# A change to a kernel

A Trainium2 kernel in raw Bass. Each change is traced through the code before it is run; then its result is given, and at the end why.

## The inputs

From the reference program:

~~~python
kernel_name = 'mk_decoder_postln_d2_seqx_r8_a44d4e'
~~~

The reference program's inputs, by name, type and shape:

~~~text
x: float32 [32, 128, 128]
ctx_1024: float32 [32, 128, 128]
mask_BxS2_bk0: bool [32, 128]
mask_Bx1xSxS2_ik1: int32 [32, 1, 128, 128]
L0_attn_Wk: float32 [128, 128]
L0_attn_Wv: float32 [128, 128]
L0_attn_Wr: float32 [128, 128]
L0_attn_Wo: float32 [128, 128]
L0_attn_spatial_decay: float32 [128]
L0_attn_spatial_first: float32 [128]
L0_attn_mix_k: float32 [128]
L0_attn_mix_v: float32 [128]
L0_attn_mix_r: float32 [128]
L0_xattn_sa_wq: float32 [128, 1024]
L0_xattn_sa_wk: float32 [128, 1024]
L0_xattn_sa_wv: float32 [128, 1024]
L0_xattn_sa_wo: float32 [1024, 128]
L0_xattn_sa_bo: float32 [128]
L0_xattn_ca_wq: float32 [128, 1024]
L0_xattn_ca_wk: float32 [128, 1024]
L0_xattn_ca_wv: float32 [128, 1024]
L0_xattn_ca_wo: float32 [1024, 128]
L0_xattn_ca_bo: float32 [128]
L0_xattn_ln1_g: float32 [128]
L0_xattn_ln1_b: float32 [128]
L0_xattn_ln2_g: float32 [128]
L0_xattn_ln2_b: float32 [128]
L0_xattn_ln3_g: float32 [128]
L0_xattn_ln3_b: float32 [128]
L0_xattn_fc1_w: float32 [128, 512]
L0_xattn_fc1_b: float32 [512]
L0_xattn_fc2_w: float32 [512, 128]
L0_xattn_fc2_b: float32 [128]
L0_ffn_norm_weight: float32 [128]
L0_ffn_gate_w: float32 [8, 128]
L0_ffn_w1: float32 [8, 256, 128]
L0_ffn_b1: float32 [8, 256]
L0_ffn_w2: float32 [8, 128, 256]
L0_ffn_b2: float32 [8, 128]
L1_attn_Wq: float32 [128, 128]
L1_attn_bq: float32 [128]
L1_attn_Wk: float32 [128, 128]
L1_attn_bk: float32 [128]
L1_attn_Wv: float32 [128, 128]
L1_attn_bv: float32 [128]
L1_attn_Wo: float32 [128, 128]
L1_attn_bo: float32 [128]
L1_xattn_Wq: float32 [128, 128]
L1_xattn_bq: float32 [128]
L1_xattn_Wk: float32 [128, 128]
L1_xattn_bk: float32 [128]
L1_xattn_Wv: float32 [128, 128]
L1_xattn_bv: float32 [128]
L1_xattn_Wo: float32 [128, 128]
L1_ffn_gate_w: float32 [8, 128]
L1_ffn_w1: float32 [8, 128, 448]
L1_ffn_w2: float32 [8, 448, 128]
L1_ffn_w3: float32 [8, 128, 448]
~~~

## The kernel

This version passes the check below. Parts that the changes do not touch are left out, as marked.

~~~python
from contextlib import ExitStack
import concourse.bass as bass
from concourse import mybir
F32 = mybir.dt.float32
BF16 = mybir.dt.bfloat16
ALU = mybir.AluOpType
ACT = mybir.ActivationFunctionType
AX = mybir.AxisListType
B, T, D = 32, 128, 128
NB = 4
NIT = B // NB
W = NB * T
# ... lines 13 to 37 left out
def build(nc, ins, out):
    ctx = ExitStack()
    with ctx:
        def sb(name, shape, dt=F32):
            return ctx.enter_context(nc.sbuf_tensor(name, shape, dt))
        def sem(name):
            return ctx.enter_context(nc.semaphore(name))
        bank = [ctx.enter_context(nc.psum_tensor(f"bank{i}", [128, BANK], F32)) for i in range(8)]
        X = sb("X", [128, B, D])
        C = sb("C", [128, B, D])
        H = sb("H", [128, B, D])
        X4 = X[:].rearrange("p (i b) d -> p i (b d)", b=NB)
# ... lines 50 to 58 left out
        half = sb("half", [128, NB])
# ... lines 60 to 64 left out
        rows = {}
        for name, n in (("sa_bo", D), ("ca_bo", D), ("ln1_g", D), ("ln1_b", D), ("ln2_g", D), ("ln2_b", D),
                        ("ln3_g", D), ("ln3_b", D), ("fc2_b", D), ("norm_w", D), ("l1_bqkv", 3 * D),
                        ("l1_bo", D), ("l1x_bv", D)):
            rows[name] = sb("row_" + name, [128, n])
        cols = {}
        for name, n in (("decay", 1), ("first", 1), ("mix_k", 1), ("mix_v", 1), ("mix_r", 1), ("fc1_b", FF // 128),
                        ("b1", E0 * HID // 128), ("l1x_bq", 1), ("l1x_bk", 1)):
            cols[name] = sb("col_" + name, [128, n])
# ... lines 74 to 76 left out
        w_l1x = wsmall[:, 8 * D:12 * D].rearrange("p (n o) -> p n o", n=4)
# ... lines 78 to 97 left out
        rstd = sb("rstd", [128, NB1])
# ... lines 99 to 105 left out
            def take(self, *shape, parts=128):
                n = 1
                for s in shape:
                    n *= s
                ap = work[0:parts, self.at:self.at + n]
                self.at += n
                assert self.at <= 18000, self.at
                if len(shape) > 1:
                    names = " ".join(f"a{i}" for i in range(len(shape)))
                    ap = ap.rearrange(f"p ({names}) -> p {names}", **{f"a{i}": s for i, s in enumerate(shape)})
                return ap
        loaded = {k: sem("loaded_" + k) for k in ("consts", "x", "rwkv", "mix", "ctx", "small", "attention", "ff", "mask", "rows",
# ... lines 118 to 125 left out
        class rk:
# ... lines 127 to 135 left out
            res_sum = signal("rk_res_sum", "dve")
            stats = signal("rk_stats", "dve")
            rstd = signal("rk_rstd", "pool")
            normed = signal("rk_normed", "dve")
        class at:
# ... lines 141 to 144 left out
            qk_sb = sem("at_qk_sb")
            v_ready = sem("at_v_ready")
            v_sb = sem("at_v_sb")
            scores = sem("at_scores")
# ... lines 149 to 154 left out
            heads_sb = sem("at_heads_sb")
            out_ready = sem("at_out_ready")
            xb_sb = sem("at_xb_sb")
            res_sum = sem("at_res_sum")
            stats = sem("at_stats")
            rstd = sem("at_rstd")
            normed = sem("at_normed")
            gained = sem("at_gained")
            affine = sem("at_affine")
        class ff:
# ... lines 165 to 170 left out
            res_sum = sem("ff_res_sum")
            stats = sem("ff_stats")
            rstd = sem("ff_rstd")
            normed = sem("ff_normed")
# ... lines 175 to 177 left out
        class g0:
            stats = sem("g0_stats")
            rstd = sem("g0_rstd")
# ... lines 181 to 188 left out
            cT = sem("g0_cT")
            cT_sb = sem("g0_cT_sb")
        class m0:
            bias = sem("m0_bias")
# ... lines 193 to 198 left out
            rstd = sem("m0_rstd")
        class l1:
# ... lines 201 to 207 left out
            qk = sem("l1_qk")
            turned_halves = sem("l1_turned_halves")
            kblk = sem("l1_kblk")
            scores = sem("l1_scores")
            maxes = sem("l1_maxes")
            probs = sem("l1_probs")
            recips = sem("l1_recips")
            probsT = sem("l1_probsT")
            probsT_act = sem("l1_probsT_act")
            probsT_dve = sem("l1_probsT_dve")
            pv = sem("l1_pv")
            heads_sb = sem("l1_heads_sb")
            v = sem("l1_v")
            v_sb = sem("l1_v_sb")
            out_ready = sem("l1_out_ready")
            xb_sb = sem("l1_xb_sb")
            res_sum = sem("l1_res_sum")
# ... lines 225 to 239 stand in the diff
            masked = sem("lx_masked")
            pv = sem("lx_pv")
            heads_sb = sem("lx_heads_sb")
# ... lines 243 to 249 stand in the diff
            xT_dve = sem("g1_xT_dve")
            logits = sem("g1_logits")
            shifted = sem("g1_shifted")
            exps = sem("g1_exps")
            chosen = sem("g1_chosen")
            counts = sem("g1_counts")
        class m1:
            zeroed = sem("m1_zeroed")
            onehot = sem("m1_onehot")
            combine = sem("m1_combine")
            disp = sem("m1_disp")
            combT = sem("m1_combT")
            up = sem("m1_up")
            silu = sem("m1_silu")
            hidden = sem("m1_hidden")
# ... lines 265 to 271 left out
            rstd = sem("m1_rstd")
            normed = sem("m1_normed")
# ... lines 274 to 276 left out
        def carry_wait(eng):
            if eng.engine == nc.gpsimd.engine:
                nc.gpsimd.tensor_tensor(carry[:, 0:1], carry[:, 1:2], carry[:, 1:2], ALU.add)
# ... lines 280 to 304 left out
        def inv_std(pool, stage, n, eps, source):
            nc.gpsimd.tensor_tensor(var[:, 0:n], source, eps, ALU.add)
            pool.drain()
            nc.gpsimd.tensor_tensor(rstd[:, 0:n], var[:, 0:n], half[:, 0:1].to_broadcast([128, n]), ALU.pow)\
                .then_inc(stage.rstd, 1)
        def normalize(dve, stage, dst, src, n):
            for b in range(n):
                last = nc.vector.tensor_scalar(dst[:, b, :], src[:, b, :], mv[:, b, 0:1], rstd[:, b:b + 1],
                                               ALU.subtract, ALU.mult)
            last.then_inc(stage.normed, 1)
        def row4(name):
            return rows[name][:, :].unsqueeze(1).to_broadcast([128, NB, D])
# ... lines 317 to 346 left out
        def rwkv_pe(pe):
# ... lines 348 to 360 left out
            def back(n, s):
                pe.wait_ge(rk.gated, done(n, 1, 1))
                pe.wait_ge(rk.res_sum, done(n, 1, 0))
# ... lines 364 to 368 left out
        def rwkv_act(act):
            def front(n, s):
# ... lines 371 to 381 left out
                nc.scalar.activation(flat(rk_eku[s]), bank[1 + 3 * s][:, :], ACT.Exp, bias=rk_u[:, 0:1])
                nc.scalar.activation(flat(rk_er[s]), bank[3 + 3 * s][:, :], ACT.Exp, scale=-1.0)\
# ... lines 384 to 387 left out
        def rwkv_dve(dve):
            def front(n, s):
                pass
            def back(n, s):
# ... lines 392 to 394 left out
                tt(rk_ekv[:, :, 1:T], rk_ek[s][:, :, 1:T], v[:, :, 0:T - 1], ALU.mult)
                nc.vector.tensor_tensor_scan(flat(rk_b), flat(rk_ew), flat(rk_ek[s]), 0.0, ALU.mult, ALU.add)
                tt(flat(rk_num), flat(rk_eku[s]), bank[2 + 3 * s][:, :], ALU.mult).then_inc(rk.kvr_used, 1)
                dve.drain()
                nc.vector.tensor_tensor_scan(flat(rk_a), flat(rk_ew), flat(rk_ekv), 0.0, ALU.mult, ALU.add)
                tt(flat(rk_b), flat(rk_b), flat(rk_eku[s]), ALU.add)
                dve.drain()
                tt(flat(rk_num), flat(rk_num), flat(rk_a), ALU.add)
                nc.vector.scalar_tensor_tensor(flat(rk_den), flat(rk_er[s]), 1.0, flat(rk_b), ALU.add, ALU.mult)
# ... lines 404 to 407 left out
                tt(flat(rk_z[s]), flat(rk_num), flat(rk_den), ALU.mult).then_inc(rk.gated, 1)
                dve.wait_ge(rk.y_ready, done(n, 1, 1))
                dve.wait_ge(rk.xT_ready, done(n, 1, 1))
                tt(res[:].rearrange("p b d -> p (b d)"), bank[7][:, :], X4[:, n, :], ALU.add)\
                    .then_inc(rk.res_sum, 1)
                dve.drain()
                norm_stats(dve, rk, res, NB)
                dve.wait_ge(rk.rstd, done(n, 1, 1))
# ... lines 416 to 436 left out
        def softmax_pe(pe, stage, n, scores, vaug, probs, probsT_sb, heads, headsT, wo, dh, wring, hook=None):
            nt = HEADS * dh // 128
            for step, g_s, g_t, g_v, b_ot, b_wo in steps():
                if g_s is not None:
                    pe.wait_ge(stage.probs, done(n, NG, g_s - 1))
                    scores(g_s)
                if b_ot is not None:
                    pe.wait_ge(stage.heads_sb, done(n, NG, (b_ot + 1) * GB))
# ... lines 445 to 464 left out
                if g_v is not None:
                    pe.wait_ge(stage.probsT_sb, done(n, NG, g_v + 1))
                    pe.wait_ge(stage.heads_sb, done(n, NG, g_v - 1))
# ... lines 468 to 484 left out
        def softmax_act(act, stage, n, nmax, probs, probsT_sb, hook=None):
            def exps(g):
                act.wait_ge(stage.maxes, done(n, NG, g + 1))
                act.wait_ge(stage.probsT, done(n, NG, g - 1))
                for h in range(GH):
                    last = nc.scalar.activation(probs[g % 2][:, h, :], bank[S_BANK + g % 2][:, h * T:(h + 1) * T],
                                                ACT.Exp, bias=nmax[:, g % 4, h:h + 1])
# ... lines 492 to 502 left out
        def softmax_dve(dve, stage, n, nmax, recip, heads, headsT, dh, out_per, xb_, hook=None):
            nt = HEADS * dh // 128
            used = 0
            for step, g_s, g_t, g_v, b_ot, b_wo in steps():
                if g_s is not None:
                    dve.wait_ge(stage.scores, done(n, NG, g_s + 1))
                    nc.vector.tensor_reduce(nmax[:, g_s % 4, :],
                                            bank[S_BANK + g_s % 2][:, :].rearrange("p (h t) -> p h t", h=GH),
                                            AX.X, ALU.max, negate=True).then_inc(stage.maxes, 1)
                if g_v is not None:
# ... lines 513 to 519 left out
                    nc.vector.tensor_tensor(
                        group_of(heads[(g_v // GB) % 2], g_v % GB, dh),
                        o[:, :, 0:dh], recip[:, g_v % 2, :].unsqueeze(2).to_broadcast([128, GH, dh]), ALU.mult)\
                        .then_inc(stage.heads_sb, 1)
# ... lines 524 to 531 left out
                if b_wo is not None:
# ... lines 533 to 535 left out
                    nc.vector.tensor_tensor(res[:, b_wo, :], bank[W_BANK + used % 2][:, 0:D],
                                            xb_[:, b_wo * D:(b_wo + 1) * D], ALU.add)\
# ... lines 538 to 561 left out
        def need(eng, s, count):
            if count > 0:
                eng.wait_ge(s, count)
# ... lines 565 to 570 left out
        def attention_pe(pe):
# ... lines 572 to 604 left out
            def score(u, pair):
# ... lines 606 to 618 left out
                last.then_inc(at.scores, 1)
# ... lines 620 to 687 left out
        def attention_act(act):
            def exps(u, g):
                act.wait_ge(at.maxes, 4 * u + g + 1)
                need(act, at.probsT, 4 * u - 4 + g + 1)
                for h in range(GH):
                    last = nc.scalar.activation(at_probs[:, g, h, :], bank[g][:, h * T:(h + 1) * T], ACT.Exp,
                                                bias=at_nmax[:, g, h:h + 1], accum_out=at_den[:, g, h:h + 1])
                last.then_inc(at.probs, 1)
            def project(step, place, u, piece):
                act.wait_ge(at.qk_ready, 4 * u + piece + 1)
                dst = (at_q, at_k)[piece // 2][u % 2][:, 4 * (piece % 2):4 * (piece % 2) + 4, :]
                if u >= 2:
                    act.wait_ge(at.scores, 2 * (u - 1))
                nc.scalar.activation(dst.rearrange("p t n -> p (t n)"), ring(step, place)[:, :], ACT.Copy,
                                     scale=DH0 ** -0.5 if piece < 2 else 1.0).then_inc(at.qk_sb, 1)
# ... lines 703 to 732 left out
        def attention_dve(dve):
            def heads(step, place, u, half):
                dve.wait_ge(at.pv, 2 * u + half + 1)
                need(dve, at.out_ready, u)
                nc.vector.tensor_copy(at_headsT[:, 4 * half:4 * half + 4, :].rearrange("p t n -> p (t n)"),
                                      ring(step, place)[:, :]).then_inc(at.heads_sb, 1)
            def greatest(u, g):
                dve.wait_ge(at.scores, 2 * u + g // 2 + 1)
                nc.vector.tensor_reduce(at_nmax[:, g, :], bank[g][:, :].rearrange("p (h t) -> p h t", h=GH),
                                        AX.X, ALU.max, negate=True).then_inc(at.maxes, 1)
            def scale(u, g):
# ... lines 744 to 749 left out
            def project(step, place, u):
                dve.wait_ge(at.qk_ready, 4 * u + 1)
                if u >= 2:
                    dve.wait_ge(at.scores, 2 * (u - 1))
                nc.vector.tensor_scalar(at_q[u % 2][:, 0:4, :].rearrange("p t n -> p (t n)"), ring(step, place)[:, :],
                                        DH0 ** -0.5, None, ALU.mult).then_inc(at.q_low_sb, 1)
            def value(step, place, u, j):
                dve.wait_ge(at.v_ready, 2 * u + j + 1)
                nc.vector.tensor_copy(at_v[u % 2][:, j * 512:(j + 1) * 512], ring(step, place)[:, :])\
                    .then_inc(at.v_sb, 1)
            for u in range(-2, UNITS + 1):
# ... lines 761 to 770 left out
                if old:
                    dve.wait_ge(at.out_ready, u)
                    dve.wait_ge(at.xb_sb, u)
                    nc.vector.tensor_tensor(at_res[s], ring(u, 2)[:, 0:D], at_xb[s], ALU.add).then_inc(at.res_sum, 1)
# ... lines 775 to 789 left out
                if old:
                    dve.wait_ge(at.rstd, u)
                    need(dve, at.gained, u - 2)
                    nc.vector.tensor_scalar(at_nrm[s], at_res[s], at_mv[s][:, 0:1], at_rstd[s][:, 0:1],
                                            ALU.subtract, ALU.mult).then_inc(at.normed, 1)
                if nxt:
                    value(u, 12, u + 1, 1)
        def attention_pool(pool):
# ... lines 798 to 806 left out
            for u in range(UNITS):
# ... lines 808 to 813 left out
                nc.gpsimd.tensor_tensor(at_rstd[s], at_var, half[:, 0:1], ALU.pow).then_inc(at.rstd, 1)
                pool.wait_ge(at.normed, u + 1)
                nc.gpsimd.tensor_tensor(at_nrm[s], at_nrm[s], rows[g][:, :], ALU.mult).then_inc(at.gained, 1)
                pool.drain()
                nc.gpsimd.tensor_tensor(H[:, b, :], at_nrm[s], rows[b_][:, :], ALU.add).then_inc(at.affine, 1)
# ... lines 819 to 893 left out
        def tail0_pe(pe):
# ... lines 895 to 920 left out
            def logits(g):
                pe.wait_ge(g0.tT_sb, g + 1)
                pe.wait_ge(ff.res_sum, min(g + 1, NIT - 1) + 1)
# ... lines 924 to 927 left out
            def shares_in(g):
# ... lines 929 to 931 left out
                last.then_inc(g0.cT, 1)
            def bias(g):
# ... lines 934 to 938 left out
                last.then_inc(m0.bias, 1)
# ... lines 940 to 982 left out
        def tail0_act(act):
# ... lines 984 to 987 left out
            def ff_gelu(g, t):
                act.wait_ge(ff.up, NFF * g + t + 1)
                need(act, ff.down, g - 1)
                nc.scalar.activation(ff_h[g % 2][:, t, :], bank[7 - t % 2][:, :], ACT.Gelu,
                                     bias=cols["fc1_b"][:, t:t + 1]).then_inc(ff.gelu, 1)
# ... lines 993 to 999 left out
            def shares_in(g):
                act.wait_ge(g0.cT, g + 1)
                need(act, m0.bias, g)
                nc.scalar.activation(m0_cT, bank[6][0:E0, :], ACT.Copy).then_inc(g0.cT_sb, 1)
            def gelu(n, e, t):
# ... lines 1005 to 1007 left out
                nc.scalar.activation(m0_h[e % 2][:, t, :], bank[k % 4][:, :], ACT.Gelu,
                                     bias=cols["b1"][:, e * NH0 + t:e * NH0 + t + 1]).then_inc(m0.gelu, 1)
# ... lines 1010 to 1029 left out
        def tail0_dve(dve):
            def init(n):
                dve.wait_ge(m0.bias, n + 1)
                nc.vector.scalar_tensor_tensor(flat4(m0_res[n % 2]), X4[:, n, :], 2.0, bank[7][:, :],
                                               ALU.mult, ALU.add).then_inc(m0.init, 1)
# ... lines 1035 to 1044 left out
            def finish(n):
                dve.wait_ge(m0.rstd, n + 1)
                scaled(m0_site, by4(X4[:, n, :]), m0_res[n % 2])
            def residual(g):
                dve.wait_ge(ff.down, g + 1)
                dve.wait_ge(ff.xb_sb, g + 1)
                nc.vector.tensor_tensor(flat4(ff_res), bank[7][:, :], flat4(ff_xb), ALU.add).then_inc(ff.res_sum, 1)
                dve.drain()
                measure(dve, ff_site, ff_res).then_inc(ff.stats, 1)
            def normal(g):
                dve.wait_ge(ff.rstd, g + 1)
                scaled(ff_site, ff_res, ff_res).then_inc(ff.normed, 1)
# ... lines 1057 to 1061 left out
            def outer_normal(g):
# ... lines 1063 to 1069 left out
                nc.vector.tensor_tensor(g0_sq, g0_sq, g0_site.mv[:, :, 1], ALU.add).then_inc(g0.stats, 1)
            def tokens(g):
                dve.wait_ge(g0.rstd, g + 1)
# ... lines 1073 to 1077 left out
            def choose(g):
# ... lines 1079 to 1083 left out
                nc.vector.tensor_tensor(g0_gap, g0_best[:, 1, :], g0_best[:, 0, :], ALU.subtract).then_inc(g0.gap, 1)
            def share(g):
# ... lines 1086 to 1096 left out
                nc.vector.tensor_tensor(combine0[g % 2], g0_hot[0], g0_hot[1], ALU.add).then_inc(g0.combine, 1)
# ... lines 1098 to 1133 left out
        def tail0_pool(pool):
            for n in range(-2, NIT + 1):
                first = n + 2 < NIT
                if first:
                    need(pool, ff.res_sum, n + 2)
                    nc.gpsimd.tensor_tensor(ff_xb, by4(H4[:, n + 2, :]), row4("fc2_b"), ALU.add).then_inc(ff.xb_sb, 1)
                if n >= 1:
                    pool.wait_ge(m0.stats, n)
                    root(pool, m0_site, m0_site.mv[:, :, 1], lneps).then_inc(m0.rstd, 1)
                if first:
                    pool.wait_ge(ff.stats, n + 3)
                    root(pool, ff_site, ff_site.mv[:, :, 1], lneps).then_inc(ff.rstd, 1)
                    pool.wait_ge(ff.normed, n + 3)
                    nc.gpsimd.tensor_tensor(ff_res, ff_res, row4("ln3_g"), ALU.mult)
                    pool.drain()
                    nc.gpsimd.tensor_tensor(ff_res, ff_res, row4("ln3_b"), ALU.add).then_inc(ff.affine, 1)
# ... lines 1150 to 1152 left out
                    root(pool, g0_site, g0_sq, rmseps).then_inc(g0.rstd, 1)
                pool.drain()
        r = Room()
        QUAD = 4
# ... lines 1157 to 1195 left out
        def attn1_pe(pe):
# ... lines 1197 to 1203 left out
            def tokens(t):
                need(pe, l1.v_sb, min(t, B - 1) + 1)
                need(pe, l1.res_sum, t - 1)
                need(pe, l1.xT_sb, min(t + 3, B))
                if t + 3 < B:
                    last = nc.tensor.transpose(bank[7][:, 0:T], X[:, t + 3, :], ident[:])
# ... lines 1210 to 1214 left out
            def project(b):
                xT = l1_xT[b % 3]
                pe.wait_ge(l1.xT_sb, b + 1)
                need(pe, l1.turned_halves, b)
                for k, w in enumerate((w_l1[:, 0:D], l1_wturned[:, 0, :], w_l1[:, D:2 * D], l1_wturned[:, 1, :])):
                    last = nc.tensor.matmul(bank[6][:, k * T:(k + 1) * T], w, xT, start=True, stop=True)
                last.then_inc(l1.qk, 1)
            def score(b, pair):
# ... lines 1223 to 1229 left out
                last.then_inc(l1.scores, 1)
# ... lines 1231 to 1236 left out
            def weigh(b):
# ... lines 1238 to 1241 left out
                pe.wait_ge(l1.v_sb, b + 1)
# ... lines 1243 to 1248 left out
            def output(t):
                if 1 <= t <= B:
                    pe.wait_ge(l1.heads_sb, t)
# ... lines 1252 to 1281 left out
        def attn1_act(act):
            def exps(b, g):
                act.wait_ge(l1.maxes, QUAD * b + g + 1)
                need(act, l1.probsT, QUAD * (b - 2) + g + 1)
                for h in range(QUAD):
                    last = nc.scalar.activation(l1_probs[b % 2][:, g, h, :], bank[g][:, h * T:(h + 1) * T], ACT.Exp,
                                                bias=l1_nmax[b % 2][:, g, h:h + 1],
# ... lines 1289 to 1315 left out
        def attn1_dve(dve):
            def greatest(b, g):
                dve.wait_ge(l1.scores, 2 * b + g // 2 + 1)
                nc.vector.tensor_reduce(l1_nmax[b % 2][:, g, :], bank[g][:, :].rearrange("p (h t) -> p h t", h=QUAD),
                                        AX.X, ALU.max, negate=True).then_inc(l1.maxes, 1)
# ... lines 1321 to 1329 left out
            def rope(b):
                dve.wait_ge(l1.qk, b + 1)
                need(dve, l1.kblk, b - 1)
                for k in range(4):
                    last = nc.vector.scalar_tensor_tensor(l1_half[b % 2][:, k // 2, k % 2, :],
                                                          bank[6][:, k * T:(k + 1) * T], l1_bias[:, k:k + 1],
                                                          l1_trig[:, k, :], ALU.add, ALU.mult)
                last.then_inc(l1.turned_halves, 1)
            def heads(b):
# ... lines 1339 to 1342 left out
                nc.vector.tensor_tensor(l1_headsT, bank[7][:, T:2 * T], l1_headsT, ALU.mult).then_inc(l1.heads_sb, 1)
            def values(b):
                dve.wait_ge(l1.v, b + 1)
                need(dve, l1.pv, b - 2)
                src, bias = (ap.rearrange("p (j s d) -> p s j d", j=QUAD, s=QUAD)
                             for ap in (bank[7][:, D:2 * D], rows["l1_bqkv"][:, 2 * D:3 * D]))
                nc.vector.tensor_tensor(l1_spots[b % 3], src, bias, ALU.add).then_inc(l1.v_sb, 1)
            def residual(b):
# ... lines 1351 to 1353 left out
                need(dve, l1.normed, b - 1)
                nc.vector.tensor_tensor(l1_res[b % 2], bank[7][:, 0:D], l1_xb[b % 2], ALU.add).then_inc(l1.res_sum, 1)
# ... lines 1356 to 1359 left out
            bias = rows["l1_bqkv"]
            halves = [ap.rearrange("p (h g d) -> p h g d", g=2, d=HD) for ap in
                      (bias[:, 0:D], bias[:, D:2 * D], l1_plain[:, 1, :], l1_plain[:, 3, :], l1_turn[:, 1, :])]
            cos_, sin_ = (ap[:, 0:HD].unsqueeze(1).to_broadcast([128, HEADS, HD]) for ap in (cosr, sinr))
            nc.vector.tensor_copy(l1_plain[:, 0, :], bias[:, 0:D])
            nc.vector.tensor_copy(l1_plain[:, 2, :], bias[:, D:2 * D])
            cos2 = l1_turn[:, 0, :].rearrange("p (h g d) -> p h g d", g=2, d=HD)
            for g in range(2):
# ... lines 1368 to 1370 left out
                last = nc.vector.tensor_scalar(halves[4][:, :, g, :], sin_, 1.0 if g else -1.0, None, ALU.mult)
            last.then_inc(l1.tables, 1)
            nc.vector.tensor_reduce(l1_slot, headmask[:, :].rearrange("p (i s) -> p s i", s=QUAD), AX.X, ALU.max)
# ... lines 1374 to 1376 left out
            for k in range(4):
                nc.vector.tensor_copy(l1_bias[:, k:k + 1], bank[4][:, k * T:k * T + 1])
                nc.vector.tensor_scalar(l1_trig[:, k, :], bank[5][:, (k % 2) * T:(k % 2 + 1) * T],
                                        DH1 ** -0.5 if k < 2 else 1.0, None, ALU.mult)
# ... lines 1381 to 1401 left out
        def attn1_pool(pool):
            def biased(b):
                need(pool, l1.res_sum, b - 1)
                nc.gpsimd.tensor_tensor(l1_xb[b % 2], X[:, b, :], rows["l1_bo"][:, :], ALU.add).then_inc(l1.xb_sb, 1)
            def keys(b):
                pool.wait_ge(l1.turned_halves, b + 1)
                need(pool, l1.scores, 2 * (b - 1))
                nc.gpsimd.tensor_tensor(l1_qk[b % 2], l1_half[b % 2][:, :, 0, :], l1_half[b % 2][:, :, 1, :], ALU.add)
                pool.drain()
                nc.gpsimd.tensor_tensor(l1_kblk[b % 2], l1_qk[b % 2][:, 1, :].unsqueeze(1).to_broadcast([128, QUAD, T]),
                                        l1_slot[:, :].unsqueeze(2).to_broadcast([128, QUAD, T]), ALU.mult)\
                    .then_inc(l1.kblk, 1)
            def inv(b):
                pool.wait_ge(l1.stats, b + 1)
                nc.gpsimd.tensor_tensor(l1_var, l1_mv[b % 2][:, 1:2], lneps[:, 0:1], ALU.add)
                pool.drain()
                nc.gpsimd.tensor_tensor(l1_rstd[b % 2], l1_var, half[:, 0:1], ALU.pow)
                pool.drain()
                nc.gpsimd.tensor_scalar(X[:, b, :], l1_res[b % 2], l1_mv[b % 2][:, 0:1], l1_rstd[b % 2][:, 0:1],
                                        ALU.subtract, ALU.mult).then_inc(l1.normed, 1)
            for t in range(-2, B + 1):
                if 0 <= t + 2 < B:
                    keys(t + 2)
# ... lines 1425 to 1427 left out
                    inv(t - 1)
            pool.drain()
        r = Room()
        QUADS = 4
        lx_xcm = [r.take(3, T) for _ in range(4)]
        lx_mi = [r.take(NB, T).bitcast(mybir.dt.int32) for _ in range(2)]
        lx_mf = [r.take(NB, T) for _ in range(2)]
        lx_q = [r.take(QUADS, T) for _ in range(2)]
        lx_k = [r.take(T) for _ in range(2)]
        lx_v = [r.take(QUADS, D) for _ in range(4)]
        lx_w = [r.take(QUADS, QUADS, T) for _ in range(2)]
        lx_headsT = r.take(D)
        lx_res = [r.take(D) for _ in range(2)]
        lx_stats = r.take(6)
        lx_mv = [r.take(2) for _ in range(2)]
# ... lines 1443 to 1449 stand in the diff
            def turn(b):
                pe.wait_ge(lx.mask_f, b // NB + 1)
                need(pe, lx.turned_sb, b)
                for k, src in enumerate((X[:, b, :], C[:, b, :], lx_mf[(b // NB) % 2][:, b % NB, :])):
                    last = nc.tensor.transpose(bank[4][:, k * T:(k + 1) * T], src, ident[:])
                last.then_inc(lx.turned, 1)
# ... lines 1456 to 1469 stand in the diff
                    last = nc.tensor.matmul(bank[i][:, :], lx_k[b % 2][p:p + 32, :],
                                            lx_q[b % 2][p:p + 32, :, :].rearrange("p s t -> p (s t)"),
                                            start=True, stop=True)
                last.then_inc(lx.scores, 1)
            def weigh(b):
# ... lines 1475 to 1480 stand in the diff
                                                lx_w[b % 2][:, j, s, :], start=(s == 0), stop=(s == QUADS - 1),
                                                skip_group_check=True)
# ... lines 1483 to 1489 stand in the diff
                if 0 <= t < B:
                    score(t)
                if t >= 1:
                    weigh(t - 1)
                if 0 <= t + 2 < B:
                    project(t + 2)
                if t + 3 < B:
# ... lines 1497 to 1511 stand in the diff
                nc.scalar.activation(lx_w[b % 2][:, i, :, :].rearrange("p s t -> p (s t)"), bank[i][:, :], ACT.Silu,
                                     scale=DH1 ** -0.5).then_inc(lx.silu, 1)
            def heads(b):
                act.wait_ge(lx.pv, b + 1)
                need(act, lx.out_ready, b)
                nc.scalar.activation(lx_headsT, bank[7][:, 0:T], ACT.Copy).then_inc(lx.heads_sb, 1)
            def turned(b):
                act.wait_ge(lx.turned, b + 1)
# ... lines 1520 to 1547 stand in the diff
                nc.vector.tensor_tensor(w, w, lx_xcm[b % 4][:, 2, :].unsqueeze(1).to_broadcast([128, QUADS, T]),
# ... lines 1549 to 1581 stand in the diff
        def attnx_pool(pool):
            def mask(n):
                pool.wait_ge((lx.mask_in_even, lx.mask_in_odd)[n % 2], 16 * (n // 2 + 1))
                need(pool, lx.turned, NB * (n - 1))
                nc.gpsimd.tensor_scalar(lx_mf[n % 2], lx_mi[n % 2], 0, 0, ALU.is_equal, ALU.is_equal)                    .then_inc(lx.mask_f, 1)
            mask(0)
            for b in range(B):
                if b % NB == 0 and b // NB + 1 < NIT:
                    mask(b // NB + 1)
# ... lines 1591 to 1598 stand in the diff
                sp.dma_start(lx_mi[n % 2], mask_dram[n]).then_inc((lx.mask_in_even, lx.mask_in_odd)[n % 2], 16)
        r = Room()
        g1_shifted = r.take(B, E1)
        g1_best = r.take(2, B)
        g1_eq = r.take(B, E1)
        g1_hot = [r.take(B, E1) for _ in range(2)]
        g1_top = r.take(B)
        g1_rest = r.take(B, E1)
        g1_max = r.take(B)
        g1_sum = r.take(B)
        g1_chosen = r.take(B * E1 // 2).bitcast(BF16)
        probs1 = r.take(B, E1)
        place1 = r.take(B, E1)
        m1_hot = [r.take(E1, CAP) for _ in range(2)]
        m1_comb = [r.take(EC) for _ in range(2)]
# ... lines 1614 to 1644 left out
        def tail1_pe(pe):
            def tokens(c):
                need(pe, (g1.xT_act, g1.xT_dve)[c % 2], (c - 4) // 2 + 1)
                for b in range(NB):
                    last = nc.tensor.transpose(bank[c % 4][:, b * T:(b + 1) * T], X[:, NB * c + b, :], ident[:])
                last.then_inc(g1.xT, 1)
# ... lines 1651 to 1657 left out
            def dispatch(b):
                pe.wait_ge(m1.onehot, hot_in(b) + 1)
                need(pe, m1.six_read, into(b))
                nc.tensor.matmul(bank[6][:, 0:EC], X[:, b, :], m1_hot[b % 2].rearrange("p e c -> p (e c)"),
# ... lines 1662 to 1744 left out
        def tail1_act(act):
            def tokens(c):
                act.wait_ge(g1.xT, c + 1)
# ... lines 1748 to 1753 left out
            def silu(k, t):
                u = tile_at(k, t)
                act.wait_ge(m1.up, u + 1)
                need(act, m1.hidden, u - 2)
                o, i = (0, 128) if t < PAIRS else (128 - REST, REST)
                nc.scalar.activation(m1_s[u % 3][o:128, :], spots(k, t)[0][0:i, 0:SLOTS], ACT.Silu).then_inc(m1.silu, 1)
# ... lines 1760 to 1777 left out
            for n in range(NIT1):
                for e in range(E1):
                    for t in range(FT1):
                        at_ = tile_at(e, t)
                        silu(n * E1 + e, t)
# ... lines 1783 to 1793 left out
        def tail1_dve(dve):
            def tokens(c):
                dve.wait_ge(g1.xT, c + 1)
                nc.vector.tensor_copy(g1_xT[c], bank[c % 4][:, :]).then_inc(g1.xT_dve, 1)
            def spread(ap):
                return ap.unsqueeze(2).to_broadcast([128, B, E1])
            def route():
                raw = bank[4][:, 0:B * E1].rearrange("p (b e) -> p b e", b=B)
                dve.wait_ge(g1.logits, NIT)
                nc.vector.tensor_reduce(g1_max, raw, AX.X, ALU.max)
                dve.drain()
                nc.vector.tensor_tensor(g1_shifted, raw, spread(g1_max), ALU.subtract).then_inc(g1.shifted, 1)
                dve.wait_ge(g1.exps, 1)
                nc.vector.tensor_reduce(g1_sum, probs1, AX.X, ALU.add)
# ... lines 1808 to 1810 left out
                nc.vector.tensor_tensor(probs1, probs1, spread(g1_sum), ALU.mult)
                dve.drain()
                top_two(dve, probs1, g1_best, g1_eq, g1_hot, g1_top, g1_rest)
                nc.vector.tensor_tensor(g1_eq, g1_hot[0], g1_hot[1], ALU.add)
# ... lines 1815 to 1817 left out
                nc.vector.tensor_tensor(place1.rearrange("p b e -> p (b e)"), bank[5][:, 0:B * E1],
                                        g1_eq.rearrange("p b e -> p (b e)"), ALU.mult)
                dve.drain()
            def onehot(b):
                nc.vector.tensor_tensor(m1_hot[b % 2], place1[:, b, :].unsqueeze(2).to_broadcast([128, E1, CAP]),
                                        slot[:, :].unsqueeze(1).to_broadcast([128, E1, CAP]), ALU.is_equal)\
# ... lines 1824 to 1829 left out
            def hidden(k, t):
                u = tile_at(k, t)
                dve.wait_ge(m1.silu, u + 1)
# ... lines 1833 to 1836 left out
                nc.vector.tensor_tensor(m1_h[k % 2][p:128, t, :], m1_s[u % 3][p:128, :], gate[p:128, 0:SLOTS], ALU.mult)\
                    .then_inc(m1.hidden, 1)
            def residual(b, src):
                dve.wait_ge(m1.y, b + 1)
                nc.vector.tensor_tensor(m1_res[:, b % NB1, :], src[:, 0:D], X[:, b, :], ALU.add)\
# ... lines 1842 to 1846 left out
            def normal(j):
                h = NB * (j % 2)
                dve.wait_ge(m1.rstd, j + 1)
                scaled(m1_site[j % 2], X[:, NB * j:NB * j + NB, :], m1_res[:, h:h + NB, :]).then_inc(m1.normed, 1)
# ... lines 1851 to 1859 left out
            for n in range(NIT1):
                for e in range(E1):
                    for t in range(FT1):
# ... lines 1863 to 1878 left out
                        if n >= 1 and b - 3 in (NB, NB1):
                            normal(2 * (n - 1) + (b - 3) // NB1)
# ... lines 1881 to 1889 left out
            for b in range(NB1):
# ... lines 1891 to 1893 left out
                if b == NB + 1:
                    normal(2 * LAST)
            normal(2 * LAST + 1)
        def tail1_pool(pool):
            def comb(b):
                pool.wait_ge(m1.onehot, hot_comb(b) + 1)
                need(pool, m1.combT, b - 1)
                nc.gpsimd.tensor_tensor(m1_comb[b % 2].rearrange("p (e c) -> p e c", e=E1), m1_hot[b % 2],
                                        probs1[:, b, :].unsqueeze(2).to_broadcast([128, E1, CAP]), ALU.mult)\
                    .then_inc(m1.combine, 1)
            def inv(j):
                pool.wait_ge(m1.stats, j + 1)
                root(pool, m1_site[j % 2], m1_site[j % 2].mv[:, :, 1], lneps).then_inc(m1.rstd, 1)
# ... lines 1907 to 1916 left out
        def tail1_sp(sp, out_v):
            for j in range(2 * NIT1):
                sp.wait_ge(m1.normed, j + 1)
                sp.dma_start(out_v[j], X[:, NB * j:NB * j + NB, :]).then_inc(stored, 16)
# ... lines 1921 to 1986 left out
        def _(pool):
# ... lines 1988 to 2008 left out
            pool.wait_ge(loaded["rows"], 16 * N_ROWS)
            pool.wait_ge(loaded["consts"], 16 * N_CONST)
# ... lines 2011 to 2029 left out
        def _(pe):
            prime(pe, "pe")
            pe.wait_ge(loaded["consts"], 16 * N_CONST)
# ... lines 2033 to 2052 left out
        def _(act):
# ... lines 2054 to 2063 left out
            act.wait_ge(loaded["rows"], 16 * N_ROWS)
# ... lines 2065 to 2074 left out
        def _(dve):
# ... lines 2076 to 2095 left out
            dve.wait_ge(loaded["consts"], 16 * N_CONST)
            dve.wait_ge(loaded["rows"], 16 * N_ROWS)
# ... lines 2098 to 2158 left out
~~~

## The check

Each version is built for the chip and then run in the instruction-level simulator with its race detector on. The run must end, and the outputs must be finite and agree with the reference within bounds. A version can fail by a data race, a semaphore race, a deadlock, NaN or inf, wrong values, a read of memory that it has not written, or a refusal by the build. The simulator fills memory that was never written with NaN and refuses most reads of bytes that still belong to an earlier tile. The race detector takes semaphore waits and drains, with what follows from them, as order. Queue order serves between TensorE's matmuls and transposes, except in the row-tile case below; on another engine it does not order a compute instruction's write after an earlier compute instruction's read, whatever the distance. It also counts as data races, when nothing orders them, two engines on one PSUM bank and 32-partition quadrant, reads included; two matmuls from different row tiles of one tiling mode into one bank and quadrant; and two Pool instructions in which different Q7 cores both read or both write the same 16 partitions, the cores being counted from each operand's start partition. A wait on an engine's compute instruction covers its earlier compute instructions. Most reads of SBUF or PSUM bytes last written under another tensor's name are refused, padding included.

## Change 1, to the kernel above

~~~diff
--- before.py
+++ after.py
@@ -225,15 +225,15 @@
             stats = sem("l1_stats")
             normed = sem("l1_normed")
         class lx:
-            consts = sem("lx_consts")
             mask_in_even = sem("lx_mask_in_even")
             mask_in_odd = sem("lx_mask_in_odd")
             mask_f = sem("lx_mask_f")
             turned = sem("lx_turned")
             turned_sb = sem("lx_turned_sb")
-            qk = sem("lx_qk")
-            qk_sb = sem("lx_qk_sb")
-            v = sem("lx_v")
+            vq = sem("lx_vq")
+            q_sb = sem("lx_q_sb")
+            k = sem("lx_k")
+            k_sb = sem("lx_k_sb")
             v_sb = sem("lx_v_sb")
             scores = sem("lx_scores")
             silu = sem("lx_silu")
@@ -243,7 +243,7 @@
             out_ready = sem("lx_out_ready")
             res_sum = sem("lx_res_sum")
             stats = sem("lx_stats")
-            rstd = sem("lx_rstd")
+            normed = sem("lx_normed")
         class g1:
             xT = sem("g1_xT")
             xT_act = sem("g1_xT_act")
@@ -1443,7 +1443,6 @@
         lx_var = r.take(1)
         lx_rstd = [r.take(1) for _ in range(2)]
         lx_slot = r.take(QUADS)
-        lx_bq = r.take(QUADS)
         lx_spots = [bass.AP(v.tensor, v.offset, [v.ap[0], [D + DH1, QUADS], [QUADS * DH1, QUADS], [1, DH1]])
                     for v in lx_v]
         def attnx_pe(pe):
@@ -1456,14 +1455,19 @@
             def project(b):
                 xT, cT = lx_xcm[b % 4][:, 0, :], lx_xcm[b % 4][:, 1, :]
                 pe.wait_ge(lx.turned_sb, b + 1)
-                need(pe, lx.qk_sb, b)
-                nc.tensor.matmul(bank[5][:, 0:T], w_l1x[:, 0, :], xT, start=True, stop=True)
-                nc.tensor.matmul(bank[5][:, T:2 * T], w_l1x[:, 1, :], cT, start=True, stop=True).then_inc(lx.qk, 1)
+                need(pe, lx.q_sb, b)
                 need(pe, lx.v_sb, b)
-                need(pe, lx.res_sum, b - 3)
-                nc.tensor.matmul(bank[6][:, 0:D], cT, w_l1x[:, 2, :], start=True, stop=True).then_inc(lx.v, 1)
+                nc.tensor.matmul(bank[5][:, 0:D], cT, w_l1x[:, 2, :], start=True, stop=True)
+                nc.tensor.matmul(bank[5][:, D:D + T], w_l1x[:, 0, :], xT, start=True, stop=True).then_inc(lx.vq, 1)
+            def key(b):
+                pe.wait_ge(lx.turned_sb, b + 1)
+                need(pe, lx.heads_sb, b - 2)
+                need(pe, lx.k_sb, b)
+                nc.tensor.matmul(bank[7][:, T:2 * T], w_l1x[:, 1, :], lx_xcm[b % 4][:, 1, :], start=True, stop=True)\
+                    .then_inc(lx.k, 1)
             def score(b):
-                pe.wait_ge(lx.qk_sb, b + 1)
+                pe.wait_ge(lx.q_sb, b + 1)
+                pe.wait_ge(lx.k_sb, b + 1)
                 need(pe, lx.silu, QUADS * b)
                 for i in range(QUADS):
                     p = 32 * i
@@ -1475,6 +1479,7 @@
                 pe.wait_ge(lx.masked, QUADS * (b + 1))
                 pe.wait_ge(lx.v_sb, b + 1)
                 need(pe, lx.heads_sb, b)
+                need(pe, lx.k_sb, min(b + 3, B))
                 for s in range(QUADS):
                     for j in range(QUADS):
                         last = nc.tensor.matmul(bank[7][32 * j:32 * j + 32, 0:T], lx_v[b % 4][:, s, 32 * j:32 * j + 32],
@@ -1483,7 +1488,7 @@
                 last.then_inc(lx.pv, 1)
             def output(b):
                 pe.wait_ge(lx.heads_sb, b + 1)
-                pe.wait_ge(lx.v_sb, min(b + 3, B - 1) + 1)
+                need(pe, lx.res_sum, b)
                 nc.tensor.matmul(bank[6][:, 0:D], lx_headsT, w_l1x[:, 3, :], start=True, stop=True)\
                     .then_inc(lx.out_ready, 1)
             for t in range(-3, B + 1):
@@ -1497,15 +1502,14 @@
                     turn(t + 3)
                 if t >= 1:
                     output(t - 1)
+                if 0 <= t + 2 < B:
+                    key(t + 2)
         def attnx_act(act):
-            def queries(b):
-                act.wait_ge(lx.qk, b + 1)
+            def keys(b):
+                act.wait_ge(lx.k, b + 1)
                 need(act, lx.scores, b - 1)
-                for s in range(QUADS):
-                    nc.scalar.activation(lx_q[b % 2][:, s, :], bank[5][:, 0:T], ACT.Identity,
-                                         scale=lx_slot[:, s:s + 1], bias=lx_bq[:, s:s + 1])
-                nc.scalar.activation(lx_k[b % 2], bank[5][:, T:2 * T], ACT.Identity, bias=cols["l1x_bk"][:, 0:1])\
-                    .then_inc(lx.qk_sb, 1)
+                nc.scalar.activation(lx_k[b % 2], bank[7][:, T:2 * T], ACT.Identity, bias=cols["l1x_bk"][:, 0:1])\
+                    .then_inc(lx.k_sb, 1)
             def silu(b, i):
                 act.wait_ge(lx.scores, b + 1)
                 need(act, lx.pv, b - 1)
@@ -1520,28 +1524,34 @@
                 need(act, lx.masked, QUADS * (b - 3))
                 nc.scalar.activation(lx_xcm[b % 4].rearrange("p k t -> p (k t)"), bank[4][:, 0:3 * T], ACT.Copy)\
                     .then_inc(lx.turned_sb, 1)
-            act.wait_ge(lx.consts, 1)
             for t in range(-3, B + 1):
                 now = 0 <= t < B
-                if 0 <= t + 1 < B:
-                    queries(t + 1)
                 if now:
                     silu(t, 0)
                     silu(t, 1)
+                    silu(t, 2)
                 if t >= 1:
                     heads(t - 1)
                 if now:
-                    silu(t, 2)
                     silu(t, 3)
                 if t + 3 < B:
                     turned(t + 3)
+                if 0 <= t + 2 < B:
+                    keys(t + 2)
         def attnx_dve(dve):
             def values(b):
-                dve.wait_ge(lx.v, b + 1)
+                dve.wait_ge(lx.vq, b + 1)
                 need(dve, lx.pv, b - 3)
                 src, bias = (ap.rearrange("p (j s d) -> p s j d", j=QUADS, s=QUADS)
-                             for ap in (bank[6][:, 0:D], rows["l1x_bv"][:, :]))
+                             for ap in (bank[5][:, 0:D], rows["l1x_bv"][:, :]))
                 nc.vector.tensor_tensor(lx_spots[b % 4], src, bias, ALU.add).then_inc(lx.v_sb, 1)
+            def queries(b):
+                dve.wait_ge(lx.vq, b + 1)
+                need(dve, lx.scores, b - 1)
+                nc.vector.scalar_tensor_tensor(lx_q[b % 2], bank[5][:, D:D + T].unsqueeze(1).to_broadcast([128, QUADS, T]),
+                                               cols["l1x_bq"][:, 0:1],
+                                               lx_slot[:, :].unsqueeze(2).to_broadcast([128, QUADS, T]),
+                                               ALU.add, ALU.mult).then_inc(lx.q_sb, 1)
             def mask(b, i):
                 dve.wait_ge(lx.silu, QUADS * b + i + 1)
                 w = lx_w[b % 2][:, i, :, :]
@@ -1549,33 +1559,27 @@
                                         ALU.mult).then_inc(lx.masked, 1)
             def residual(b):
                 dve.wait_ge(lx.out_ready, b + 1)
+                need(dve, lx.normed, b - 1)
                 nc.vector.tensor_tensor(lx_res[b % 2], bank[6][:, 0:D], X[:, b, :], ALU.add).then_inc(lx.res_sum, 1)
                 dve.drain()
                 nc.vector.bn_stats(lx_stats, lx_res[b % 2])
                 dve.drain()
                 nc.vector.bn_aggr(lx_mv[b % 2], lx_stats).then_inc(lx.stats, 1)
-            def normal(b):
-                dve.wait_ge(lx.rstd, b + 1)
-                nc.vector.tensor_scalar(X[:, b, :], lx_res[b % 2], lx_mv[b % 2][:, 0:1], lx_rstd[b % 2][:, 0:1],
-                                        ALU.subtract, ALU.mult)
             nc.vector.tensor_reduce(lx_slot, headmask[:, :].rearrange("p (i s) -> p s i", s=QUADS), AX.X, ALU.max)
-            dve.drain()
-            nc.vector.tensor_scalar(lx_bq, lx_slot, cols["l1x_bq"][:, 0:1], None, ALU.mult).then_inc(lx.consts, 1)
             for v in lx_v:
                 nc.vector.memset(v, 0.0)
             dve.drain()
-            for t in range(-2, B + 2):
+            for t in range(-2, B + 1):
                 now = 0 <= t < B
                 if now:
                     mask(t, 0)
                     mask(t, 1)
                 if 0 <= t + 2 < B:
                     values(t + 2)
+                    queries(t + 2)
                 if now:
                     mask(t, 2)
-                if t >= 2:
-                    normal(t - 2)
-                if 1 <= t <= B:
+                if t >= 1:
                     residual(t - 1)
                 if now:
                     mask(t, 3)
@@ -1591,8 +1595,10 @@
                 pool.wait_ge(lx.stats, b + 1)
                 nc.gpsimd.tensor_tensor(lx_var, lx_mv[b % 2][:, 1:2], lneps[:, 0:1], ALU.add)
                 pool.drain()
-                nc.gpsimd.tensor_tensor(lx_rstd[b % 2], lx_var, half[:, 0:1], ALU.pow).then_inc(lx.rstd, 1)
+                nc.gpsimd.tensor_tensor(lx_rstd[b % 2], lx_var, half[:, 0:1], ALU.pow)
                 pool.drain()
+                nc.gpsimd.tensor_scalar(X[:, b, :], lx_res[b % 2], lx_mv[b % 2][:, 0:1], lx_rstd[b % 2][:, 0:1],
+                                        ALU.subtract, ALU.mult).then_inc(lx.normed, 1)
         def attnx_sp(sp, mask_dram):
             for n in range(NIT):
                 need(sp, lx.mask_f, n - 1)
~~~

### Trace

1. The diff in order.
   - Semaphores: `consts, qk, qk_sb, v, rstd` leave `lx`; `vq, q_sb, k, k_sb, normed` enter (five out, five in).
   - `lx_bq` is no longer taken from the room.
   - PE `project`: V goes to `bank[5][:, 0:D]`, Q to `bank[5][:, D:D + T]`. New `key(b)` writes `bank[7][:, T:2 * T]`. `score` waits `q_sb` and `k_sb`.
   - `weigh` also waits `k_sb` at `min(b + 3, B)`. `output` waits `res_sum` at b. `key(t + 2)` ends each PE trip.
   - ACT: `queries` is replaced by `keys`, last in the trip; `silu(t, 2)` moves ahead of `heads`; the `consts` wait goes.
   - DVE: `values` reads bank 5; new `queries`; `residual` waits `normed`; `normal` and the trip t = B + 1 go.
   - Pool: `inv` ends with the normalisation into `X[:, b, :]`, incrementing `normed`.

2. Does any removed semaphore keep a user? `lx.consts` had its wait in ACT and its increment in DVE, both removed. `qk`, `qk_sb`, `v` and `rstd` lose both sides in the hunks. The semaphore count is unchanged and the room shrinks by four columns.

3. Bank 5. `project(b)` waits `need(pe, lx.q_sb, b)` and `need(pe, lx.v_sb, b)`. Its two matmuls use disjoint columns, 0-127 and 128-255. The second `start=True` clears bits over the bank but not data, as the Trainium skill's PSUM page states, and neither product accumulates further, so V stays. `vq` is on the second matmul, and matmuls complete in program order by the TensorE page. Both DVE readers wait `vq` at b + 1. At b = 1, PE waits for `q_sb` = 1 and `v_sb` = 1, so DVE has left the bank. Closed.

4. Bank 7 now holds pv in columns 0-127 and keys in 128-255, shared by PE and ACT. Can a PE write meet an ACT read? At trip t = 1, `weigh(0)` waits `k_sb` = min(3, 32) = 3. `key(2)` was issued at the end of trip 0 and `keys(2)` ends ACT trip 0, so the wait is reachable and covers the last key read. Then `key(3)` waits `heads_sb` = 1, which is `heads(0)` finished, and `k_sb` = 3. At t = 10, `weigh(9)` waits `k_sb` 12, and `key(12)` waits `heads_sb` 10. At t = 31, `weigh(30)` waits `k_sb` 32 and no key follows; at t = 32, `weigh(31)` waits 32. In the first trips `key(0)`, `key(1)` and `key(2)` have no pv before them, and `key(1)` waits `k_sb` 1. Does a key's clear break a pv sum? All sixteen matmuls of a `weigh` finish before `heads`, and `key` waits `heads`. The bank is strictly alternated.

5. Bank 6 holds only `output`. `need(pe, lx.res_sum, b)` means `residual(b - 1)` has read it. The wait on `v_sb` in `output` has no purpose once V left bank 6. Closed.

6. Is `queries` legal and equal in value? `scalar_tensor_tensor` takes one PSUM tensor (broadcast view), one SBUF tensor `lx_slot` and a `[128, 1]` scalar `cols["l1x_bq"]`; the PSUM page allows one PSUM tensor input. The output is `[128, 4, 128]` in SBUF, matching both inputs. It gives (q + bq)·slot, where the old code gave q·slot + bq·slot: the same value. `lx_slot` is written by the DVE reduce; the `dve.drain()` after the memsets precedes the loop, so the read is ordered. The first drain between reduce and `lx_bq` is no longer needed, since `lx_bq` is gone. The write to `lx_q[b % 2]` waits `lx.scores` b - 1, which is `score(b - 2)` done.

7. `keys` writes `lx_k[b % 2]` after `lx.scores` b - 1, the same rule. `score(b)` waits both counts at b + 1. Does dropping `act.wait_ge(lx.consts, 1)` leave `l1x_bk` unordered with its load? ACT has `act.wait_ge(loaded["rows"], 16 * N_ROWS)` in its body; which group carries the columns is left out. `cols["fc1_b"]` and `cols["b1"]` are read by ACT in an earlier phase, without any wait visible there. The old `consts` wait ordered a DVE op that read `l1x_bq`. No fault is shown.

8. `lx_xcm[b % 4]`: `key(b)` reads slice 1 at trip b - 2, later than before. `turned(b + 4)` overwrites it after `lx.turned` = b + 5, raised by `turn(b + 4)` at PE trip b + 1. That wait covers earlier PE instructions, `key(b)` included. `masked` 4(b + 1) covers the DVE mask reads. `lx_v[b % 4]` keeps its `pv` b - 3 wait.

9. Can the trips lock? Take t = 5.
   - PE: `score(5)` needs `q_sb` 6, `k_sb` 6, `silu` 20, all from trips up to 4. `weigh(4)` needs `masked` 20 (DVE trip 4), `v_sb` 5, `heads_sb` 4, `k_sb` 7 (ACT trip 4). `project(7)` needs `q_sb` 7 and `v_sb` 7 (DVE trip 4). `turn(8)` needs `mask_f` 3. `output(4)` needs `heads_sb` 5 and `res_sum` 4 (`residual(3)`, DVE trip 4). `key(7)` needs `heads_sb` 5 and `k_sb` 7.
   - ACT: `silu(5, 0..2)` need `scores` 6 and `pv` 4, then `heads(4)` needs `pv` 5 and `out_ready` 4, then `silu(5, 3)`, `turned(8)`, `keys(7)` with `scores` 6.
   - DVE: masks 0 and 1 need `silu` 22; `values(7)` and `queries(7)` need `vq` 8; mask 2 needs `silu` 23, issued before `heads`; `residual(4)` needs `out_ready` 5 and `normed` 3; mask 3 follows.
   - Pool: `mask(2)` sits at b = 4, after `inv(3)`, whose `stats` 4 comes from `output(3)` at PE trip 4, before `turn(8)`. It needs `turned` 4.
   Every wait points backward. At t = 32 only `weigh(31)`, `output(31)`, `heads(31)` and `residual(31)` remain. No cycle.

10. Pool `inv(b)`. `pow` writes `lx_rstd`, `pool.drain()` follows, then `tensor_scalar` reads it, with the operand form that `attn1_pool` also uses, all in SBUF from partition 0. In trip b + 1 `lx_var` is rewritten after the trip b drain that covers the `pow` read; `lx_rstd[b % 2]` is rewritten in trip b + 2 after the drains of b + 1. DVE's `residual(b + 2)` overwrites `lx_res` and `lx_mv` after `normed` = b + 1, so `inv(b)` has finished. `X[:, b, :]` is written after `stats`, which follows the DVE read; that follows `out_ready` b + 1, covering the PE `turn(b)`.

11. The last `X[:, 31, :]` write has no drain behind it in `attnx_pool`, while `attn1_pool` has one, and in-phase waits reach only `normed` 30. Do the next phase's transposes of X see it? The boundary code is left out. The old `attnx_dve` ended with `normal(31)` writing X and no drain or increment after it, so the boundary orders an undrained DVE write. This stays the only open point.

12. DVE reuse after `normal` left: `lx_stats` is rewritten only after the `dve.drain()` in `residual`, which covers the previous `bn_aggr` read. `lx_res` rewrites follow earlier drains.

13. Weighing: no fault follows from the printed lines. The riskiest new access is `key` sharing bank 7 with pv, closed by `need(pe, lx.heads_sb, b - 2)` and `need(pe, lx.k_sb, min(b + 3, B))`. The remaining risk is a data race at the phase end on the Pool's last X write. The forecast is a pass.

Verdict before the run: it passes the check (chance of passing: 80 in 100).

### Result

The version passed the check. It also gave the right result on a Trainium2 chip.

## Why change 1 passed

A near version failed with a data race:

~~~text
PsumBankConflict: PSUM bank conflict (core 0): DVE READ(bank5) and the earlier PE WRITE(bank5) both use PSUM bank 5, partitions 0-31, and nothing orders them: the earlier instruction is PE instruction #7612 and engine DVE is only synchronized with PE instructions through #7611.
Prior Instruction I-12816 :  PE Matmult out=[dt.float32@bank5_set+128:[[512, 128], [1, 128]]] in=[dt.float32@work_set:[[18000, 128], [1, 128]], dt.float32@wsmall_set+1024:[[1536, 128], [1, 128]]] start_tensor_calc=True stop_tensor_calc=True tile_size=(128, 128) tile_position=(0, 0)  update:S[lx_q]++1
[cut]
~~~

From that version to this one:

~~~diff
--- before.py
+++ after.py
@@ -231,9 +231,8 @@
             turned = sem("lx_turned")
             turned_sb = sem("lx_turned_sb")
-            q = sem("lx_q")
+            vq = sem("lx_vq")
             q_sb = sem("lx_q_sb")
             k = sem("lx_k")
             k_sb = sem("lx_k_sb")
-            v = sem("lx_v")
             v_sb = sem("lx_v_sb")
             scores = sem("lx_scores")
@@ -1459,6 +1458,6 @@
                 need(pe, lx.q_sb, b)
                 need(pe, lx.v_sb, b)
-                nc.tensor.matmul(bank[5][:, 0:D], cT, w_l1x[:, 2, :], start=True, stop=True).then_inc(lx.v, 1)
-                nc.tensor.matmul(bank[5][:, D:D + T], w_l1x[:, 0, :], xT, start=True, stop=True).then_inc(lx.q, 1)
+                nc.tensor.matmul(bank[5][:, 0:D], cT, w_l1x[:, 2, :], start=True, stop=True)
+                nc.tensor.matmul(bank[5][:, D:D + T], w_l1x[:, 0, :], xT, start=True, stop=True).then_inc(lx.vq, 1)
             def key(b):
                 pe.wait_ge(lx.turned_sb, b + 1)
@@ -1542,5 +1541,5 @@
         def attnx_dve(dve):
             def values(b):
-                dve.wait_ge(lx.v, b + 1)
+                dve.wait_ge(lx.vq, b + 1)
                 need(dve, lx.pv, b - 3)
                 src, bias = (ap.rearrange("p (j s d) -> p s j d", j=QUADS, s=QUADS)
@@ -1548,5 +1547,5 @@
                 nc.vector.tensor_tensor(lx_spots[b % 4], src, bias, ALU.add).then_inc(lx.v_sb, 1)
             def queries(b):
-                dve.wait_ge(lx.q, b + 1)
+                dve.wait_ge(lx.vq, b + 1)
                 need(dve, lx.scores, b - 1)
                 nc.vector.scalar_tensor_tensor(lx_q[b % 2], bank[5][:, D:D + T].unsqueeze(1).to_broadcast([128, QUADS, T]),
~~~

The easiest place to break is bank 5, where the V and Q products now sit side by side and DVE reads both. The columns are disjoint, 0-127 and 128-255, but the message and the Trainium skill's PSUM page count conflicts by bank and 32-partition quadrant, not by address.

This version puts a single `.then_inc(lx.vq, 1)` on the second matmul, and both `values` and `queries` wait `lx.vq` at b + 1. TensorE completes matmuls in program order, so no DVE read of bank 5 starts before both writes have ended. In the other direction, `need(pe, lx.q_sb, b)` and `need(pe, lx.v_sb, b)` hold the next `project` until both DVE reads are done.

The near version raised `lx.v` on the first matmul, and `values` waited only for that. The Q matmul, which the message shows writing `bank5_set+128` with `update:S[lx_q]++1`, was then unordered with a DVE read of bank 5. DVE was synchronized through #7611, one short of #7612. The reader is not named, but is likely `values`, since `queries` waited `lx.q`.

Bank 7 is kept safe by the waits of `key` and `weigh` on `heads_sb` and `k_sb`.

The trace in hindsight. The forecast was right. Step 3 decided it: one increment on the second matmul, awaited by both DVE readers. Step 4 closed the same risk in bank 7 with correct counts. Steps 1, 9 and 10 use a wrong name: `attnx_pool` has no `inv`, and the lines so called stand directly in its loop over b, which leaves their order as traced.

Step 7, on which group loads the columns, and step 11, on the end of the phase, rested partly on left-out lines. The pass shows that the checker finds no race at either place: the last Pool write into X is ordered for the next phase, though by which line is not printed. Step 13 names bank 7 as the riskiest access; the near version's message points to bank 5.

To carry over. When two matmul outputs are moved into one PSUM bank and 32-partition quadrant, check that every reader on another engine waits for the last of those matmuls, even where it reads only the columns of the first, unless the later matmul waits for that reader, as `key` waits for `heads` in bank 7.
